# A change to a kernel

A Trainium2 kernel in raw Bass. Each change is traced through the code before it is run; then its result is given, and at the end why.

## The inputs

The reference program's inputs, by name, type and shape:

~~~text
L0_attn_X: float32 [8, 512, 128]
L0_attn_W_in: float32 [128, 4096]
L0_attn_b_in: float32 [4096]
L0_attn_W_out: float32 [1024, 128]
L0_attn_b_out: float32 [128]
L0_ffn_W1: float32 [8, 128, 512]
L0_ffn_b1: float32 [8, 512]
L0_ffn_W2: float32 [8, 512, 128]
L0_ffn_b2: float32 [8, 128]
L0_ffn_Wr: float32 [128, 8]
L0_ffn_br: float32 [8]
L1_attn_W_q: float32 [128, 128]
L1_attn_b_q: float32 [128]
L1_attn_W_k: float32 [128, 128]
L1_attn_b_k: float32 [128]
L1_attn_W_v: float32 [128, 128]
L1_attn_b_v: float32 [128]
L1_attn_W_o: float32 [128, 128]
L1_attn_b_o: float32 [128]
L1_ffn_w_router: float32 [128]
L1_ffn_w_block: float32 [128, 128]
~~~

## The kernel

This version passes the check below. Parts that the changes do not touch are left out, as marked.

~~~python
from contextlib import ExitStack
import numpy as np
import concourse.bass as bass
from concourse import mybir
ALU = mybir.AluOpType
ACT = mybir.ActivationFunctionType
AX = mybir.AxisListType
F32 = mybir.dt.float32
F32R = mybir.dt.float32r
P = 128
B, T, D = 8, 512, 128
NC = T // P
# ... lines 13 to 17 left out
NE, FF = 8, 512
NF = FF // P
TOP_K = 2
# ... lines 21 to 25 left out
def build(nc, a, out):
    def scratch(name, shape):
        return nc.dram_tensor(name, shape, F32, kind="Internal").ap()
# ... lines 29 to 36 stand in the diff
    return m
def build_attention(nc, a, x1, dsum, drec):
    with ExitStack() as ctx:
        def sb(name, shape, dt=F32):
            return ctx.enter_context(nc.sbuf_tensor(name, shape, dt))
        def psum(name, shape):
            return ctx.enter_context(nc.psum_tensor(name, shape, F32))
# ... lines 44 to 52 left out
        xs = [sb("xh", [P, T], F32R), sb("xl", [P, T], F32R)]
# ... lines 54 to 59 left out
        ident = sb("ident1", [P, P])
# ... lines 61 to 73 left out
        xc = sb("xc", [P, NC, D])
# ... lines 75 to 150 left out
        def _(sp):
            X = a["X"].rearrange("(b c p) d -> b p c d", c=NC, p=P)
            def load_x(tile, b, sem):
                sp.dma_start(tile[:, :, :], X[bass.ds(b, 1)].rearrange("o p c d -> p (o c) d")).then_inc(sem, 16)
            load_x(xa, 0, s_xa)
            sp.dma_start(ident[:, :], a["c_ident"]).then_inc(s_ident, 16)
# ... lines 157 to 159 left out
            sp.dma_start(staged[:, 0:n // QUADS], W[:, 0:n // QUADS]).then_inc(s_w_in, 16)
            sp.dma_start(bqkg[:, :, :], a["b_qkg"]).then_inc(s_in, 16)
            sp.dma_start(nsel[:, :, :], a["c_nsel"]).then_inc(s_in, 16)
            sp.dma_start(bv[:, :], a["b_v"].partition_broadcast(P)).then_inc(s_in, 16)
            sp.dma_start(wout[:, :, :], a["W_out"].rearrange("(g p) d -> p g d", p=P)).then_inc(s_in, 16)
            sp.dma_start(bout[:, :], a["b_out"].rearrange("(p o) -> p o", o=1)).then_inc(s_in, 16)
            sp.dma_start(staged[:, n // QUADS:n], W[:, n // QUADS:]).then_inc(s_rest_in, 16)
            sp.dma_start(staged[:, n:n + H0 * E0], a["W_v"]).then_inc(s_rest_in, 16)
            load_x(xc, 0, s_xc)
            def normalizer(b, q):
                j = b * QUADS + q
                sp.wait_ge(s_srow, 4 * (j + 1))
                sp.dma_start(dsum[q:q + 1, :, 0, :], srow[64:65, :, :]).then_inc(s_sum_out, 16)
                sp.dma_start(dsum[q:q + 1, :, 1, :], srow[0:1, :, :]).then_inc(s_sum_out, 16)
                sp.wait_ge(s_sum_out, 32 * (j + 1))
# ... lines 175 to 347 left out
        def _(dve):
# ... lines 349 to 429 left out
            def normalize(b, q):
# ... lines 431 to 433 left out
                nc.vector.tensor_tensor(hT[:, 2 * q:2 * q + 2, :], hT[:, 2 * q:2 * q + 2, :],
                                        gT[:, 2 * q:2 * q + 2, :], ALU.mult).then_inc(s_hT, 1)
            def output(b):
                n = out_base(b)
                bank_out(n)
                nc.vector.tensor_scalar(oT[:, :], pj[:, 0, :], bout[:, 0:1], None, ALU.add).then_inc(s_pj_free, 1)
            def add_output(b):
# ... lines 441 to 443 left out
                nc.vector.tensor_tensor(xc[:, :, :], xc[:, :, :], pj[:, 1, :].rearrange("p (c d) -> p c d", c=NC),
                                        ALU.add).then_inc(s_pj_free, 1)
# ... lines 446 to 496 left out
            nc.vector.tensor_tensor(lo, source, hi.bitcast(F32), ALU.subtract).then_inc(s_wsplit, 1)
# ... lines 498 to 522 left out
        def _(act):
            def weights(b, q):
# ... lines 525 to 528 left out
                def ln(u):
                    act.wait_ge(s_sqrt, j * 4 + u + 1)
                    nc.scalar.activation(w[:, slot, u, :, :], w[:, slot, u, :, :], ACT.Ln, bias=ATT_EPS).then_inc(s_ln, 1)
# ... lines 532 to 542 left out
            for source, hi, lo in weights_to_split()[1:]:
                nc.scalar.copy(hi, source).then_inc(s_rest_h, 1)
# ... lines 545 to 557 left out
def layernorm_apply(nc, dve, x, b, xn, mv, std, rstd, n, s_std, s_rstd, s_xn):
# ... lines 559 to 561 left out
    for c in range(NC):
        nc.vector.tensor_scalar(xn[:, c, :], chunk(x, b, c), mv[:, c, 0:1], rstd[:, c:c + 1],
                                ALU.subtract, ALU.mult).then_inc(s_xn, 1)
def root(nc, act, std, mv, n, s_mv, s_std):
    act.wait_ge(s_mv, NC * (n + 1))
# ... lines 567 to 573 stand in the diff
        def psum(name, shape):
            return ctx.enter_context(nc.psum_tensor(name, shape, F32))
        x = sb("x", [P, B * NC, D])
        ident = sb("ident", [P, P])
        w1 = sb("w1", [P, NE, FF])
        w1s = [sb("w1_h", [P, NE, FF], F32R), sb("w1_l", [P, NE, FF], F32R)]
# ... lines 580 to 586 stand in the diff
        bq = sb("bq", [P, 1])
        wkv = sb("wkv", [P, 2 * D])
# ... lines 589 to 595 left out
        etri = sb("etri", [P, NE, NE])
        ttri = sb("ttri", [P, (2 * NC - 1) * P])
        holder = sb("holder2", [P, 1])
        stats_f = sb("stats_f", [P, NC, 6])
        mv_f = sb("mv_f", [P, NC, 2])
        std_f = sb("std_f", [P, NC])
        rstd_f = sb("rstd_f", [P, NC])
        xn_f = sb("xn_f", [P, NC, D])
        xT_f = sb("xT_f", [P, T])
        lg = sb("lg", [P, NC, NE])
        pr = sb("pr", [P, NC, NE])
        m4 = sb("m4", [P, NC])
        i4 = sb("i4", [P, NC])
# ... lines 609 to 621 stand in the diff
        rstd_t = sb("rstd_t", [P, NC])
        xn_t = sb("xn_t", [P, NC, D])
        xT_t = sb("xT_t", [P, T])
        yT = sb("yT", [P, T])
        qT = sb("qT", [P, T])
# ... lines 627 to 630 left out
        o1 = sb("o1", [P, NC, D])
        o1T = sb("o1T", [P, T])
        prod = sb("prod", [P, NC, D])
        score = sb("score", [P, NC])
# ... lines 635 to 659 stand in the diff
            (wkv[:, :], a["W_kv"]), (bkv[:, :], a["b_kv"].partition_broadcast(P)),
            (wo[:, :], a["W_o"]), (bo[:, :], a["b_o"].partition_broadcast(P)),
            (wrt[:, :], a["w_router"].partition_broadcast(P)), (wblk[:, :], a["w_block"]),
            (dec[:, :], a["c_dec"]), (hmask[:, :], a["c_hmask"]), (ttri[:, :], a["c_ttri"]),
        ]
        N_F = 13
        N_T = 13
        def over(t, n):
            t = t[tuple(slice(None) for _ in t.shape)]
            return t.unsqueeze(len(t.shape)).to_broadcast(list(t.shape) + [n])
        def every(t, n):
# ... lines 671 to 677 stand in the diff
            sp.dma_start(x[:, 0:NC, :], x1[0]).then_inc(S["in_x"], 16)
            for dst, src in front_loads:
                sp.dma_start(dst, src).then_inc(S["in_front"], 16)
            for e in range(NE):
                sp.dma_start(w1[:, e, :], a["W1"][e]).then_inc(in_w1[e], 16)
                sp.dma_start(w2[:, e * NF:(e + 1) * NF, :], a["W2"][e].rearrange("(k p) d -> p k d", p=P)).then_inc(in_w2[e], 16)
            sp.dma_start(x[:, NC:, :].rearrange("p (b c) d -> p b c d", c=NC),
# ... lines 685 to 733 stand in the diff
                act.wait_ge(S["turn_t"], 2 * t + n + 1)
                nc.scalar.copy(xT_t[:, :], ta[:, :]).then_inc(S["xT_t"], 1)
            def relu_q(t):
                act.wait_ge(S["qT_ps"], t + 1)
                nc.scalar.activation(qT[:, :], ta[:, :], ACT.Relu, bias=bq[:, 0:1]).then_inc(S["qT"], 1)
            def turned_o1(t):
                act.wait_ge(S["o1T_ps"], t + 1)
                nc.scalar.copy(o1T[:, :], ta[:, :]).then_inc(S["o1T"], 1)
# ... lines 742 to 811 stand in the diff
                for c in range(NC):
                    m = nc.tensor.matmul(lg_ps[:, c * NE:(c + 1) * NE], xT_f[:, c * P:(c + 1) * P], wr[:, :],
# ... lines 814 to 827 stand in the diff
                for c in range(NC):
# ... lines 829 to 834 stand in the diff
                    m = nc.tensor.matmul(tb[:, c // 2, (c % 2) * 2 * D:(c % 2 + 1) * 2 * D], xT_t[:, c * P:(c + 1) * P],
                                         wkv[:, :], start=(c % 2 == 0), stop=True, skip_group_check=True)
                m.then_inc(S["kv_ps"], 1)
            def keys_values(t):
                pe.wait_ge(S["kv"], t + 1)
                pe.wait_ge(S["qT"], t + 1)
                for c in range(NC):
                    m = nc.tensor.matmul(ta[:, 0:D + 1], kv[:, c, 0:D], kv[:, c, D:2 * D + 1], start=(c == 0), stop=(c == NC - 1))
                m.then_inc(S["kvm_ps"], 1)
            def numerators(t):
                pe.wait_ge(S["kvm"], t + 1)
                for c in range(NC):
                    m = nc.tensor.matmul(tb[:, c // 2, (c % 2) * 2 * D:(c % 2) * 2 * D + D + H1], qT[:, c * P:(c + 1) * P],
                                         kvm[:, :], start=(c % 2 == 0), stop=True, skip_group_check=True)
                m.then_inc(S["nd_ps"], 1)
            def turn_o1(t):
                pe.wait_ge(S["o1"], t + 1)
                for c in range(NC):
                    m = nc.tensor.transpose(ta[:, c * P:(c + 1) * P], o1[:, c, :], ident[:, :])
                m.then_inc(S["o1T_ps"], 1)
            def linear_output(t):
# ... lines 856 to 860 left out
            def scores(t):
                pe.wait_ge(S["score_col"], t + 1)
                for c in range(NC):
                    m = nc.tensor.transpose(tb[:, 1, c * P:(c + 1) * P], score[:, c:c + 1].to_broadcast([P, P]), ident[:, :])
                m.then_inc(S["score_ps"], 1)
            def processed(t):
                pe.wait_ge(S["xT_t"], 2 * t + 2)
                for c in range(NC):
# ... lines 869 to 982 stand in the diff
            place = {}
            def link(chain, per_batch, b, ins):
# ... lines 985 to 987 left out
            def front_stats(f):
                layernorm_stats(nc, dve, x, f, stats_f, mv_f, f, S["stats_f"], S["mv_f"], holder[:, :])
            def front_norm(f):
                layernorm_apply(nc, dve, x, f, xn_f, mv_f, std_f[:, :], rstd_f[:, :], f, S["std_f"], S["rstd_f"], S["xn_f"])
            def lf(f, ins):
                link("chain_f", N_F, f, ins)
            def lt(t, ins):
                link("chain_t", N_T, t, ins)
            def softmax_start(f):
                dve.wait_ge(S["logits"], f + 1)
# ... lines 998 to 1001 left out
            def softmax_end(f):
                dve.wait_ge(S["exp"], f + 1)
                lf(f, V.tensor_reduce(m4[:, :], pr[:, :, :], AX.X, ALU.add))
                lf(f, V.reciprocal(i4[:, :], m4[:, :]))
                lf(f, V.tensor_tensor(pr[:, :, :], pr[:, :, :], over(i4, NE), ALU.mult))
            def expert_ranks(f):
                pj_ = pr[:, :, :].unsqueeze(2).to_broadcast([P, NC, NE, NE])
                pe_ = over(pr, NE)
                V.tensor_tensor(gt[:, :, :, :], pj_, pe_, ALU.is_gt)
                lf(f, V.tensor_tensor(eq[:, :, :, :], pj_, pe_, ALU.is_equal))
                lf(f, V.tensor_tensor(eq[:, :, :, :], eq[:, :, :, :], every(etri, NC), ALU.mult))
# ... lines 1013 to 1033 stand in the diff
                layernorm_apply(nc, dve, x, t, xn_t, mv_t, std_t[:, :], rstd_t[:, :], 2 * t + n,
                                S["std_t"], S["rstd_t"], S["xn_t"])
            def add_kv_bias(t):
                dve.wait_ge(S["kv_ps"], t + 1)
                lt(t, V.tensor_tensor(kv[:, :, 0:2 * D], tb[:, :, :].rearrange("p g (c d) -> p (g c) d", c=2),
                                      every(bkv, NC), ALU.add))
            def decayed_keys(t):
                V.scalar_tensor_tensor(kv[:, :, 0:D], kv[:, :, 0:D], 0.0, over(dec, D), ALU.max, ALU.mult).then_inc(S["kv"], 1)
            def mask_heads(t):
                dve.wait_ge(S["kvm_ps"], t + 1)
                V.tensor_tensor(kvm[:, 0:D], ta[:, 0:D], hmask[:, 0:D], ALU.mult)
                V.tensor_scalar(kvm[:, D:D + H1], hmask[:, D:D + H1], ta[:, D:D + 1], None, ALU.mult).then_inc(S["kvm"], 1)
            nd = tb[:, :, :].rearrange("p g (c d) -> p (g c) d", c=2)
            def denominators(t):
                dve.wait_ge(S["nd_ps"], t + 1)
                lt(t, V.tensor_tensor(den[:, :, :], nd[:, :, D:D + H1], over(dec, H1), ALU.mult))
                lt(t, V.tensor_scalar(den[:, :, :], den[:, :, :], LIN_EPS, None, ALU.add))
                lt(t, V.reciprocal(rden[:, :, :], den[:, :, :]))
                lt(t, V.tensor_tensor(rden[:, :, :], rden[:, :, :], over(dec, H1), ALU.mult))
            def divide(t):
# ... lines 1054 to 1061 stand in the diff
                dve.wait_ge(S["xn_t"], NC * (2 * t + 2))
                lt(t, V.tensor_tensor(prod[:, :, :], xn_t[:, :, :], every(wrt, NC), ALU.mult))
                V.tensor_reduce(score[:, :], prod[:, :, :], AX.X, ALU.add).then_inc(S["score_col"], 1)
            def token_ranks(t, c):
                dve.wait_ge(S["score_ps"], t + 1)
                V.tensor_scalar(scr[:, 0, c, :], tb[:, 1, :], score[:, c:c + 1], None, ALU.is_gt, ALU.add, accum_out=above[:, 0, c:c + 1])
                ins = V.scalar_tensor_tensor(scr[:, 1, c, :], tb[:, 1, :], score[:, c:c + 1],
                                             ttri[:, (NC - 1 - c) * P:(2 * NC - 1 - c) * P], ALU.is_equal, ALU.mult,
                                             accum_out=above[:, 1, c:c + 1])
                if c == NC - 1:
                    lt(t, ins)
            def kept(t):
                lt(t, V.tensor_tensor(above[:, 0, :], above[:, 0, :], above[:, 1, :], ALU.add))
# ... lines 1075 to 1081 stand in the diff
            def result_kept(t):
                dve.wait_ge(S["gel"], t + 1)
                for c in range(NC):
                    ins = V.scalar_tensor_tensor(res[:, c, :], gel[:, c, :], keep[:, 0, c:c + 1], res[:, c, :], ALU.mult, ALU.add)
                ins.then_inc(S["res"], 1)
            def split_w1(e):
                dve.wait_ge(in_w1[e], 16)
# ... lines 1089 to 1192 stand in the diff
    for i in range(2):
        for v in range(2):
            nsel[64 * v:64 * v + 64, i, 64 * i + 32 * v] = 1
# ... lines 1196 to 1198 left out
    etri = np.broadcast_to((e[None, :] < e[:, None]).astype(f), (P, NE, NE)).copy()
# ... lines 1200 to 1232 left out
~~~

## The check

Each version is built for the chip and then run in the instruction-level simulator with its race detector on. The run must end, and the outputs must be finite and agree with the reference within bounds. A version can fail by a data race, a semaphore race, a deadlock, NaN or inf, wrong values, a read of memory that it has not written, or a refusal by the build. The simulator fills memory that was never written with NaN and refuses most reads of bytes that still belong to an earlier tile.

## Change 1, to the kernel above

~~~diff
--- before.py
+++ after.py
@@ -29,8 +29,9 @@
     x1 = scratch("x1", (B, P, NC, D))
     dsum = scratch("head_sums", (QUADS, 2, 2, T))
     drec = scratch("head_recips", (QUADS, 2, 2, T))
+    rwd = scratch("routing", (2, NE, T))
     build_attention(nc, a, x1, dsum, drec)
-    build_rest(nc, a, x1, out)
+    build_rest(nc, a, x1, rwd, out)
 def product(nc, out, lhsT, rhs, start=True, stop=True):
     for i, (u, v) in enumerate(((0, 0), (1, 0), (0, 1))):
         m = nc.tensor.matmul(out, lhsT[u], rhs[v], start=start and i == 0, stop=stop and i == 2)
@@ -567,7 +568,7 @@
     nc.scalar.activation(std, mv[:, :, 1], ACT.Sqrt, bias=LN_EPS).then_inc(s_std, 1)
 def chunk(x, b, c):
     return x[:, bass.ds(b * NC + c, 1), :].rearrange("p o d -> p (o d)")
-def build_rest(nc, a, x1, out):
+def build_rest(nc, a, x1, rwd, out):
     with ExitStack() as ctx:
         def sb(name, shape, dt=F32):
             return ctx.enter_context(nc.sbuf_tensor(name, shape, dt))
@@ -580,7 +581,7 @@
         w2 = sb("w2", [P, NE * NF, D])
         w2s = [sb("w2_h", [P, NE * NF, D], F32R), sb("w2_l", [P, NE * NF, D], F32R)]
         b1 = sb("b1", [P, NE * NF])
-        b2 = sb("b2", [NE, D])
+        b2 = sb("b2", [P, NE])
         wr = sb("wr", [P, NE])
         br = sb("br", [P, NE])
         wq = sb("wq", [P, D])
@@ -609,13 +610,13 @@
         gt = sb("gt", [P, NC, NE, NE])
         eq = sb("eq", [P, NC, NE, NE])
         rank = sb("rank", [P, NC, NE])
-        rw_next = sb("rw_next", [P, NC, NE])
         rw = sb("rw", [P, NC, NE])
         rwT = sb("rwT", [NE, T])
-        xs = [sb("xs_h", [P, T], F32R), sb("xs_l", [P, T], F32R)]
-        hr = sb("hr", [P, 2, T])
-        hm = sb("hm", [P, 4, T])
-        hms = [sb("hm_h", [P, 8, T], F32R), sb("hm_l", [P, 8, T], F32R)]
+        xs = [sb("xs_h", [P, 2, T], F32R), sb("xs_l", [P, 2, T], F32R)]
+        rb = [sb("rb", [P, NE, T])[:, :, :], w2[:, :, :].rearrange("p (e k) d -> p e (k d)", e=NE)]
+        hr = sb("hr", [P, 2, 2, T])
+        hrs = [sb("hr_h", [P, 3, 2, T], F32R), sb("hr_l", [P, 3, 2, T], F32R)]
+        ye = sb("ye", [P, T])
         stats_t = sb("stats_t", [P, NC, 6])
         mv_t = sb("mv_t", [P, NC, 2])
         std_t = sb("std_t", [P, NC])
@@ -635,25 +636,24 @@
         scr = w1[:, :, :].rearrange("p (i c) t -> p i c t", i=2)
         above = sb("above", [P, 2, NC])
         keep = sb("keep", [P, 2, NC])
-        gel = sb("gel", [P, NC, D])
-        res = sb("res", [P, NC, D])
+        gel, res = o1, prod
         z = psum("z", [P, 2, T])
-        y = psum("y", [P, T])
-        rb = psum("rb", [P, 2, T])
+        y = psum("y", [P, 2, T])
         ta = psum("ta", [P, T])
+        fa = psum("fa", [P, T])
         tb = psum("tb", [P, 2, T])
         names = """in_x in_rest_x in_front in_tail ones2 w1s chain_f chain_t
-                 stats_f mv_f std_f rstd_f xn_f turn_f xT_f logits exp rw_next rwT_ps rwT xs rb z hr hm hmh hml w2s y yT yT_ps
+                 stats_f mv_f std_f rstd_f xn_f turn_f xT_f logits exp rw rwT_ps rwT rwd rb xs z hr hrh hrl w2s y ye ya yT_ps
                  stats_t mv_t std_t rstd_t xn_t turn_t xT_t qT_ps qT kv_ps kv kvm_ps kvm nd_ps o1 o1T_ps o1T y1_ps
                  score_col score_ps blk gel res out_dma""".split()
         S = {n: ctx.enter_context(nc.semaphore("s_" + n)) for n in names}
         in_w1 = [ctx.enter_context(nc.semaphore(f"s_in_w1_{e}")) for e in range(NE)]
         in_w2 = [ctx.enter_context(nc.semaphore(f"s_in_w2_{e}")) for e in range(NE)]
         NU = NE * NF
-        AHEAD = 5
+        AHEAD = 6
         front_loads = [
             (ident[:, :], a["c_ident"]), (wr[:, :], a["Wr"]), (br[:, :], a["br"].partition_broadcast(P)),
-            (etri[:, :, :], a["c_etri"]), (b1[:, :], a["b1"]), (b2[:, :], a["b2"]),
+            (etri[:, :, :], a["c_etri"]), (b1[:, :], a["b1"]), (b2[:, :], a["b2"].rearrange("e d -> d e")),
         ]
         tail_loads = [
             (wq[:, :], a["W_q"]), (bq[:, :], a["b_q"].rearrange("(p o) -> p o", o=1)),
@@ -671,7 +671,7 @@
             t = t[tuple(slice(None) for _ in t.shape)]
             return t.unsqueeze(1).to_broadcast([t.shape[0], n] + list(t.shape[1:]))
         nat = "p (c d) -> p c d"
-        lg_ps = tb[:, 1, T - NC * NE:T]
+        lg_ps = fa[:, 0:NC * NE]
         block = ctx.enter_context(nc.Block())
         @block.sync
         def _(sp):
@@ -685,49 +685,49 @@
                          x1[1:].rearrange("b p c d -> p b c d")).then_inc(S["in_rest_x"], 16)
             for dst, src in tail_loads:
                 sp.dma_start(dst, src).then_inc(S["in_tail"], 16)
-            with sp.Fori(0, B) as b:
-                sp.wait_ge(S["res"], b + 1)
-                sp.dma_start(out[bass.ds(b, 1)].rearrange("o (c p) d -> p (o c) d", p=P), res[:, :, :]).then_inc(S["out_dma"], 16)
-            sp.wait_ge(S["out_dma"], 16 * B + 1)
+            def spread_routing(f):
+                sp.wait_ge(S["rwT"], f + 1)
+                sp.dma_start(rwd[f % 2], rwT[:, :]).then_inc(S["rwd"], 16)
+                sp.wait_ge(S["rwd"], 16 * (f + 1))
+                if f == 1:
+                    sp.wait_ge(S["w2s"], 2 * NE)
+                sp.dma_start(rb[f % 2], rwd[f % 2].partition_broadcast(P)).then_inc(S["rb"], 16)
+            def store(t):
+                sp.wait_ge(S["res"], t + 1)
+                sp.dma_start(out[t].rearrange("(c p) d -> p c d", p=P), res[:, :, :]).then_inc(S["out_dma"], 16)
+            spread_routing(0)
+            spread_routing(1)
+            spread_routing(2)
+            for t in range(B):
+                store(t)
+                if t + 3 < B:
+                    spread_routing(t + 3)
+            sp.wait_ge(S["out_dma"], 16 * B)
         @block.gpsimd
         def _(pool):
             nc.gpsimd.memset(kv[:, :, 2 * D:2 * D + 1], 1.0).then_inc(S["ones2"], 1)
-            nc.gpsimd.memset(res[:, :, :], 0.0).then_inc(S["out_dma"], 1)
-            def split_w2(e):
+            for e in range(NE):
                 experts = slice(e * NF, (e + 1) * NF)
                 pool.wait_ge(in_w2[e], 16)
                 nc.gpsimd.tensor_copy(w2s[0][:, experts, :], w2[:, experts, :]).then_inc(S["w2s"], 1)
                 pool.wait_ge(S["w2s"], 2 * e + 1)
                 nc.gpsimd.tensor_tensor(w2s[1][:, experts, :], w2[:, experts, :], w2s[0][:, experts, :].bitcast(F32),
                                         ALU.subtract).then_inc(S["w2s"], 1)
-            def low_parts(b):
-                for k in range(NU):
-                    if isinstance(b, int) and b == 0 and k % NF == 1 and k // NF + 2 < NE:
-                        split_w2(k // NF + 2)
-                    pool.wait_ge(S["hmh"], b * NU + k + 1)
-                    nc.gpsimd.tensor_tensor(hms[1][:, k % 8, :], hm[:, k % 4, :], hms[0][:, k % 8, :].bitcast(F32),
-                                            ALU.subtract).then_inc(S["hml"], 1)
-            split_w2(0)
-            split_w2(1)
-            low_parts(0)
-            with pool.Fori(1, B) as b:
-                low_parts(b)
         @block.scalar
         def _(act):
             def root_f(f):
                 root(nc, act, std_f[:, :], mv_f, f, S["mv_f"], S["std_f"])
             def turned_f(f):
                 act.wait_ge(S["turn_f"], f + 1)
-                nc.scalar.copy(xT_f[:, :], ta[:, :]).then_inc(S["xT_f"], 1)
+                nc.scalar.copy(xT_f[:, :], fa[:, :]).then_inc(S["xT_f"], 1)
             def exponential(f):
                 act.wait_ge(S["chain_f"], N_F * f + 3)
                 nc.scalar.activation(pr[:, :, :], lg[:, :, :], ACT.Exp).then_inc(S["exp"], 1)
             def turned_routing(f):
                 act.wait_ge(S["rwT_ps"], f + 1)
-                nc.scalar.copy(rwT[:, :], ta[0:NE, :]).then_inc(S["rwT"], 1)
-            def experts_sum(t):
-                act.wait_ge(S["y"], t + 1)
-                nc.scalar.copy(yT[:, :], y[:, :]).then_inc(S["yT"], 1)
+                if f >= 1:
+                    act.wait_ge(S["rwd"], 16 * f)
+                nc.scalar.copy(rwT[:, :], fa[0:NE, :]).then_inc(S["rwT"], 1)
             def root_t(t, n):
                 root(nc, act, std_t[:, :], mv_t, 2 * t + n, S["mv_t"], S["std_t"])
             def turned_t(t, n):
@@ -742,70 +742,68 @@
             def gelu(t):
                 act.wait_ge(S["blk"], t + 1)
                 nc.scalar.activation(gel[:, :, :], tb[:, 0, :].rearrange(nat, c=NC), ACT.Gelu_apprx_tanh).then_inc(S["gel"], 1)
-            def high_part(b, k):
-                act.wait_ge(S["hm"], b * NU + k + 1)
-                nc.scalar.copy(hms[0][:, k % 8, :], hm[:, k % 4, :]).then_inc(S["hmh"], 1)
-            def batch(b, tail=True, front=True):
-                t, f = b - 1, b + 1
-                for k in range(NU):
-                    if tail:
-                        if k == 4:
-                            experts_sum(t)
-                        if k == 6:
-                            root_t(t, 0)
-                        if k == 10:
-                            turned_t(t, 0)
-                        if k == 12:
-                            relu_q(t)
-                        if k == 20:
-                            turned_o1(t)
-                        if k == 23:
-                            root_t(t, 1)
-                        if k == 26:
-                            turned_t(t, 1)
-                        if k == 28:
-                            gelu(t)
-                    if front:
-                        if k == 9:
-                            root_f(f)
-                        if k == 14:
-                            turned_f(f)
-                        if k == 17:
-                            exponential(f)
-                        if k == 23:
-                            turned_routing(f)
+            def hidden(n):
+                j = n // 2
+                act.wait_ge(S["z"], n + 1)
+                if n % 2 == 0 and j >= 2:
+                    act.wait_ge(S["hrl"], j - 1)
+                nc.scalar.activation(hr[:, j % 2, n % 2, :], z[:, n % 2, :], ACT.Relu,
+                                     bias=b1[:, n % NU:n % NU + 1]).then_inc(S["hr"], 1)
+            def high_part(j):
+                act.wait_ge(S["hr"], 2 * j + 2)
+                nc.scalar.copy(hrs[0][:, j % 3, :, :], hr[:, j % 2, :, :]).then_inc(S["hrh"], 1)
+            def step(b, k):
+                t, u, f = b - 1, b - 2, b + 1
+                if 0 <= u < B:
+                    if k == 3:
+                        turned_t(u, 1)
+                    if k == 6:
+                        gelu(u)
+                if 0 <= t < B:
+                    if k == 10:
+                        root_t(t, 0)
+                    if k == 16:
+                        turned_t(t, 0)
+                    if k == 19:
+                        relu_q(t)
+                    if k == 26:
+                        turned_o1(t)
+                    if k == 30:
+                        root_t(t, 1)
+                if f < B:
+                    if k == 16:
+                        root_f(f)
+                    if k == 20:
+                        turned_f(f)
+                    if k == 23:
+                        exponential(f)
+                    if k == 30:
+                        turned_routing(f)
+                if b < B:
                     n = b * NU + k
-                    act.wait_ge(S["z"], n + 1)
-                    if not isinstance(n, int) or n >= 2:
-                        act.wait_ge(S["hm"], n - 1)
-                    nc.scalar.activation(hr[:, k % 2, :], z[:, k % 2, :], ACT.Relu, bias=b1[:, k:k + 1]).then_inc(S["hr"], 1)
-                    if k >= 1:
-                        high_part(b, k - 1)
-                high_part(b, NU - 1)
+                    hidden(n)
+                    if n % 2 == 0 and n >= 2:
+                        high_part(n // 2 - 1)
+                elif (b, k) == (B, 0):
+                    high_part(B * NU // 2 - 1)
             root_f(0)
             turned_f(0)
             exponential(0)
             turned_routing(0)
             act.wait_ge(S["in_front"], 16 * len(front_loads))
-            batch(0, tail=False)
-            act.wait_ge(S["in_tail"], 16 * len(tail_loads))
-            with act.Fori(1, B - 1) as b:
-                batch(b)
-            batch(B - 1, front=False)
-            experts_sum(B - 1)
-            root_t(B - 1, 0)
-            turned_t(B - 1, 0)
-            relu_q(B - 1)
-            turned_o1(B - 1)
-            root_t(B - 1, 1)
-            turned_t(B - 1, 1)
-            gelu(B - 1)
+            for b in range(B + 2):
+                if b == 1:
+                    act.wait_ge(S["in_tail"], 16 * len(tail_loads))
+                for k in range(NU):
+                    step(b, k)
         @block.tensor
         def _(pe):
             def turn_f(f):
                 pe.wait_ge(S["xn_f"], NC * (f + 1))
-                for c in range(NC):
-                    m = nc.tensor.transpose(ta[:, c * P:(c + 1) * P], xn_f[:, c, :], ident[:, :])
+                if f >= 2:
+                    pe.wait_ge(S["chain_t"], N_T * (f - 2) + 1)
+                for c in range(NC):
+                    m = nc.tensor.transpose(fa[:, c * P:(c + 1) * P], xn_f[:, c, :], ident[:, :])
                 m.then_inc(S["turn_f"], 1)
             def logits(f):
                 pe.wait_ge(S["xT_f"], f + 1)
@@ -814,14 +812,15 @@
                                          start=(c == 0), stop=True, skip_group_check=True)
                 m.then_inc(S["logits"], 1)
             def turn_routing(f):
-                pe.wait_ge(S["rw_next"], f + 1)
-                for c in range(NC):
-                    m = nc.tensor.transpose(ta[0:NE, c * P:(c + 1) * P], rw_next[:, c, :], ident[:, :])
+                pe.wait_ge(S["rw"], f + 1)
+                for c in range(NC):
+                    m = nc.tensor.transpose(fa[0:NE, c * P:(c + 1) * P], rw[:, c, :], ident[:, :])
                 m.then_inc(S["rwT_ps"], 1)
             def turn_sum(t):
-                pe.wait_ge(S["yT"], t + 1)
-                for c in range(NC):
-                    m = nc.tensor.transpose(ta[:, c * P:(c + 1) * P], yT[:, c * P:(c + 1) * P], ident[:, :])
+                pe.wait_ge(S["ya"], (NE - 1) * (t + 1))
+                pe.wait_ge(S["rwT"], min(t + 2, B))
+                for c in range(NC):
+                    m = nc.tensor.transpose(fa[:, c * P:(c + 1) * P], yT[:, c * P:(c + 1) * P], ident[:, :])
                 m.then_inc(S["yT_ps"], 1)
             def turn_t(t, n):
                 pe.wait_ge(S["xn_t"], NC * (2 * t + n + 1))
@@ -829,6 +828,8 @@
                     m = nc.tensor.transpose(ta[:, c * P:(c + 1) * P], xn_t[:, c, :], ident[:, :])
                 m.then_inc(S["turn_t"], 1)
             def qkv(t):
+                if t >= 1:
+                    pe.wait_ge(S["chain_t"], N_T * t)
                 pe.wait_ge(S["xT_t"], 2 * t + 1)
                 nc.tensor.matmul(ta[:, :], wq[:, :], xT_t[:, :], start=True, stop=True).then_inc(S["qT_ps"], 1)
                 for c in range(NC):
@@ -869,114 +870,74 @@
                     m = nc.tensor.matmul(tb[:, 0, c * P:(c + 1) * P], xT_t[:, c * P:(c + 1) * P], wblk[:, :],
                                          start=(c == 0), stop=True, skip_group_check=True)
                 m.then_inc(S["blk"], 1)
-            def spread(b, e):
-                if e >= 2:
-                    pe.wait_ge(S["hm"], b * NU + (e - 1) * NF)
-                elif not isinstance(b, int) or b >= 1:
-                    pe.wait_ge(S["hm"], b * NU + (e - 1) * NF)
-                for c in range(NC):
-                    m = nc.tensor.transpose(rb[:, e % 2, c * P:(c + 1) * P],
-                                            rw[:, c, e:e + 1].to_broadcast([P, P]), ident[:, :])
-                m.then_inc(S["rb"], 1)
-            def hidden(b, k):
-                n = b * NU + k
-                if not isinstance(n, int) or n >= 2:
+            def hidden(n):
+                b, k = n // NU, n % NU
+                if k == 0:
+                    pe.wait_ge(S["xs"], 2 * b + 2)
+                if n >= 2:
                     pe.wait_ge(S["hr"], n - 1)
-                if isinstance(b, int) and b == 0 and k % NF == 0:
+                if b == 0 and k % NF == 0:
                     pe.wait_ge(S["w1s"], 2 * (k // NF) + 2)
-                product(nc, z[:, k % 2, :], [w[:, k // NF, (k % NF) * P:(k % NF + 1) * P] for w in w1s],
-                        [v[:, :] for v in xs]).then_inc(S["z"], 1)
-            def batch(b, tail=True, front=True):
-                t, f = b - 1, b + 1
-                if tail:
-                    pe.wait_ge(S["yT"], t + 1)
-                pe.wait_ge(S["rwT"], b + 1)
-                nc.tensor.matmul(y[:, :], b2[:, :], rwT[:, :], start=True, stop=False)
-                for k in range(NU):
-                    if tail:
-                        if k == 0:
-                            turn_sum(t)
-                        if k == 5:
-                            turn_t(t, 0)
-                        if k == 7:
-                            if not isinstance(t, int) or t >= 1:
-                                pe.wait_ge(S["chain_t"], N_T * t)
-                            qkv(t)
-                        if k == 11:
-                            if front:
-                                pe.wait_ge(S["xT_f"], f + 1)
-                            keys_values(t)
-                        if k == 13:
-                            if front:
-                                pe.wait_ge(S["chain_f"], N_F * f + 1)
-                            numerators(t)
-                        if k == 16:
-                            turn_o1(t)
-                        if k == 17:
-                            linear_output(t)
-                        if k == 22:
-                            if front:
-                                pe.wait_ge(S["rwT"], f + 1)
-                            turn_t(t, 1)
-                        if k == 23:
-                            scores(t)
-                        if k == 23:
-                            processed(t)
-                    if front:
-                        if k == 9:
-                            if tail:
-                                pe.wait_ge(S["qT"], t + 1)
-                            turn_f(f)
-                        if k == 11:
-                            logits(f)
-                        if k == 18:
-                            turn_routing(f)
-                        if k == 28:
-                            spread(f, 0)
-                        if k == 30:
-                            spread(f, 1)
-                    if k % NF == 1 and k // NF + 2 < NE:
-                        spread(b, k // NF + 2)
-                    if isinstance(b, int) and b == 0 and k % NF == 0:
-                        pe.wait_ge(S["w2s"], 2 * (k // NF) + 2)
-                    pe.wait_ge(S["hml"], b * NU + k + 1)
-                    m = product(nc, y[:, :], [w[:, k, :] for w in w2s], [v[:, k % 8, :] for v in hms],
-                                start=False, stop=(k == NU - 1))
-                    if k == NU - 1:
-                        m.then_inc(S["y"], 1)
-                    if k + AHEAD < NU:
-                        hidden(b, k + AHEAD)
-                    elif front:
-                        if k + AHEAD == NU:
-                            pe.wait_ge(S["xs"], 3 * f + 3)
-                        hidden(f, k + AHEAD - NU)
+                product(nc, z[:, n % 2, :], [w[:, k // NF, (k % NF) * P:(k % NF + 1) * P] for w in w1s],
+                        [v[:, b % 2, :] for v in xs]).then_inc(S["z"], 1)
+            def expert(n):
+                b, k, g, i = n // NU, n % NU, n // NF, n % NF
+                if i == 0 and g >= 2:
+                    pe.wait_ge(S["ye"], g - 1)
+                if b == 0 and i == 0:
+                    pe.wait_ge(S["w2s"], 2 * g + 2)
+                if n % 2 == 0:
+                    pe.wait_ge(S["hrl"], n // 2 + 1)
+                m = product(nc, y[:, g % 2, :], [w[:, k, :] for w in w2s], [v[:, n // 2 % 3, n % 2, :] for v in hrs],
+                            start=(i == 0), stop=(i == NF - 1))
+                if i == NF - 1:
+                    m.then_inc(S["y"], 1)
+            def step(b, k):
+                t, u, f = b - 1, b - 2, b + 1
+                if 0 <= u < B:
+                    if k == 0:
+                        processed(u)
+                if 0 <= t < B:
+                    if k == 3:
+                        turn_sum(t)
+                    if k == 10:
+                        turn_t(t, 0)
+                    if k == 13:
+                        qkv(t)
+                    if k == 16:
+                        keys_values(t)
+                    if k == 18:
+                        numerators(t)
+                    if k == 20:
+                        turn_o1(t)
+                    if k == 23:
+                        linear_output(t)
+                    if k == 29:
+                        turn_t(t, 1)
+                        scores(t)
+                if f < B:
+                    if k == 14:
+                        turn_f(f)
+                    if k == 17:
+                        logits(f)
+                    if k == 24:
+                        turn_routing(f)
+                if b < B:
+                    n = b * NU + k
+                    expert(n)
+                    if n + AHEAD < B * NU:
+                        hidden(n + AHEAD)
             pe.wait_ge(S["in_front"], 16 * len(front_loads))
             turn_f(0)
             logits(0)
             turn_routing(0)
-            pe.wait_ge(S["xs"], 3)
-            spread(0, 0)
-            spread(0, 1)
-            for k in range(AHEAD):
-                hidden(0, k)
-            batch(0, tail=False)
-            pe.wait_ge(S["in_tail"], 16 * len(tail_loads))
-            batch(1)
-            with pe.Fori(2, B - 1) as b:
-                batch(b)
-            batch(B - 1, front=False)
-            t = B - 1
-            turn_sum(t)
-            turn_t(t, 0)
-            pe.wait_ge(S["chain_t"], N_T * t)
-            qkv(t)
-            keys_values(t)
-            numerators(t)
-            turn_o1(t)
-            linear_output(t)
-            turn_t(t, 1)
-            scores(t)
-            processed(t)
+            for n in range(AHEAD):
+                hidden(n)
+            for b in range(B + 2):
+                if b == 1:
+                    pe.wait_ge(S["in_tail"], 16 * len(tail_loads))
+                for k in range(NU):
+                    step(b, k)
         @block.vector
         def _(dve):
             V = nc.vector
@@ -1013,21 +974,19 @@
                 lf(f, V.tensor_tensor(gt[:, :, :, :], gt[:, :, :, :], eq[:, :, :, :], ALU.add))
             def routing(f):
                 lf(f, V.tensor_reduce(rank[:, :, :], gt[:, :, :, :], AX.X, ALU.add))
-                lf(f, V.scalar_tensor_tensor(rw_next[:, :, :], rank[:, :, :], float(TOP_K), pr[:, :, :], ALU.is_lt, ALU.mult))
-                lf(f, V.tensor_reduce(m4[:, :], rw_next[:, :, :], AX.X, ALU.add))
+                lf(f, V.scalar_tensor_tensor(rw[:, :, :], rank[:, :, :], float(TOP_K), pr[:, :, :], ALU.is_lt, ALU.mult))
+                lf(f, V.tensor_reduce(m4[:, :], rw[:, :, :], AX.X, ALU.add))
                 lf(f, V.reciprocal(i4[:, :], m4[:, :]))
-                V.tensor_tensor(rw_next[:, :, :], rw_next[:, :, :], over(i4, NE), ALU.mult).then_inc(S["rw_next"], 1)
+                V.tensor_tensor(rw[:, :, :], rw[:, :, :], over(i4, NE), ALU.mult).then_inc(S["rw"], 1)
             def hand_over(f):
                 dve.wait_ge(S["xT_f"], f + 1)
-                V.tensor_copy(xs[0][:, :], xT_f[:, :]).then_inc(S["xs"], 1)
-                dve.wait_ge(S["rw_next"], f + 1)
-                V.tensor_copy(rw[:, :, :], rw_next[:, :, :]).then_inc(S["xs"], 1)
-                dve.wait_ge(S["xs"], 3 * f + 2)
-                V.tensor_tensor(xs[1][:, :], xT_f[:, :], xs[0][:, :].bitcast(F32), ALU.subtract).then_inc(S["xs"], 1)
+                V.tensor_copy(xs[0][:, f % 2, :], xT_f[:, :]).then_inc(S["xs"], 1)
+                dve.wait_ge(S["xs"], 2 * f + 1)
+                V.tensor_tensor(xs[1][:, f % 2, :], xT_f[:, :], xs[0][:, f % 2, :].bitcast(F32), ALU.subtract).then_inc(S["xs"], 1)
             def add_experts(t):
                 dve.wait_ge(S["yT_ps"], t + 1)
-                xc = x[:, bass.ds(t * NC, NC), :]
-                lt(t, V.tensor_tensor(xc, xc, ta[:, :].rearrange(nat, c=NC), ALU.add))
+                xc = x[:, t * NC:(t + 1) * NC, :]
+                lt(t, V.tensor_tensor(xc, xc, fa[:, :].rearrange(nat, c=NC), ALU.add))
             def tail_stats(t, n):
                 layernorm_stats(nc, dve, x, t, stats_t, mv_t, 2 * t + n, S["stats_t"], S["mv_t"], holder[:, :])
             def tail_norm(t, n):
@@ -1054,8 +1013,10 @@
                 V.tensor_tensor(o1[:, :, :].rearrange("p c (h e) -> p c h e", e=E1),
                                 nd[:, :, 0:D].rearrange("p c (h e) -> p c h e", e=E1), over(rden, E1), ALU.mult).then_inc(S["o1"], 1)
             def add_linear(t):
-                xc = x[:, bass.ds(t * NC, NC), :]
+                xc = x[:, t * NC:(t + 1) * NC, :]
                 dve.wait_ge(S["y1_ps"], t + 1)
+                if t >= 1:
+                    dve.wait_ge(S["out_dma"], 16 * t)
                 lt(t, V.tensor_tensor(prod[:, :, :], tb[:, 0, :].rearrange(nat, c=NC), every(bo, NC), ALU.add))
                 lt(t, V.tensor_tensor(xc, xc, prod[:, :, :], ALU.add))
             def token_scores(t):
@@ -1075,7 +1036,6 @@
                 V.tensor_scalar(keep[:, 0, :], above[:, 0, :], float(KEEP), None, ALU.is_lt)
                 lt(t, V.tensor_scalar(keep[:, 1, :], above[:, 0, :], float(KEEP), None, ALU.is_ge))
             def result_others(t):
-                dve.wait_ge(S["out_dma"], 16 * t + 1)
                 for c in range(NC):
                     ins = V.scalar_tensor_tensor(res[:, c, :], xn_t[:, c, :], keep[:, 1, c:c + 1], chunk(x, t, c), ALU.mult, ALU.add)
                 lt(t, ins)
@@ -1089,104 +1049,99 @@
                 V.tensor_copy(w1s[0][:, e, :], w1[:, e, :]).then_inc(S["w1s"], 1)
                 dve.wait_ge(S["w1s"], 2 * e + 1)
                 V.tensor_tensor(w1s[1][:, e, :], w1[:, e, :], w1s[0][:, e, :].bitcast(F32), ALU.subtract).then_inc(S["w1s"], 1)
-            def finish(t, k):
-                if k < NC:
-                    token_ranks(t, k)
-                else:
-                    kept(t)
-                    result_others(t)
-                    result_kept(t)
-            def batch(b, finishes=True, tail=True, front=True):
-                t, f = b - 1, b + 1
-                for k in range(NU):
-                    if finishes and k <= NC:
-                        finish(t - 1, k)
-                    if not front and k >= NU - 3:
-                        finish(t, k - (NU - 3))
-                    if tail:
-                        if k == 5:
-                            add_experts(t)
-                            tail_stats(t, 0)
-                        if k == 7:
-                            tail_norm(t, 0)
-                        if k == 12:
-                            add_kv_bias(t)
-                        if k == 13:
-                            decayed_keys(t)
-                        if k == 16:
-                            mask_heads(t)
-                        if k == 18:
-                            denominators(t)
-                            divide(t)
-                        if k == 22:
-                            add_linear(t)
-                            tail_stats(t, 1)
-                        if k == 24:
-                            tail_norm(t, 1)
-                        if k == 25:
-                            token_scores(t)
-                    if front:
-                        if k == 8:
-                            front_stats(f)
-                        if k == 10:
-                            front_norm(f)
-                        if k == 16:
-                            softmax_start(f)
-                        if k == 18:
-                            softmax_end(f)
-                        if k == 19:
-                            expert_ranks(f)
-                        if k == 20:
-                            routing(f)
-                        if k == 31:
-                            dve.wait_ge(S["z"], b * NU + NU)
-                            hand_over(f)
-                    if isinstance(b, int) and b == 0 and k % NF == 1 and k // NF + 2 < NE:
-                        split_w1(k // NF + 2)
-                    if isinstance(b, int) and b == 0 and k == 2:
-                        dve.wait_ge(S["in_rest_x"], 16)
-                    n = b * NU + k
-                    if k % NF == 0:
-                        dve.wait_ge(S["rb"], b * NE + k // NF + 1)
-                    dve.wait_ge(S["hr"], n + 1)
-                    if not isinstance(n, int) or n >= 4:
-                        dve.wait_ge(S["hml"], n - 3)
-                    V.tensor_tensor(hm[:, k % 4, :], hr[:, k % 2, :], rb[:, (k // NF) % 2, :], ALU.mult).then_inc(S["hm"], 1)
+            def low_part(j):
+                dve.wait_ge(S["hrh"], j + 1)
+                V.tensor_tensor(hrs[1][:, j % 3, :, :], hr[:, j % 2, :, :], hrs[0][:, j % 3, :, :].bitcast(F32),
+                                ALU.subtract).then_inc(S["hrl"], 1)
+            def weigh(g):
+                b, e = g // NE, g % NE
+                dve.wait_ge(S["y"], g + 1)
+                if e == 0:
+                    dve.wait_ge(S["rb"], 16 * (b + 1))
+                    if b >= 1:
+                        dve.wait_ge(S["yT_ps"], b)
+                V.scalar_tensor_tensor(yT[:, :] if e == 0 else ye[:, :], y[:, g % 2, :], b2[:, e:e + 1],
+                                       rb[b % 2][:, e, :], ALU.add, ALU.mult).then_inc(S["ye"], 1)
+            def add_weighed(g):
+                b, e = g // NE, g % NE
+                if e:
+                    dve.wait_ge(S["ye"], g + 1)
+                    if e >= 2:
+                        dve.wait_ge(S["ya"], (NE - 1) * b + e - 1)
+                    V.tensor_tensor(yT[:, :], yT[:, :], ye[:, :], ALU.add).then_inc(S["ya"], 1)
+            def step(b, k):
+                t, u, f = b - 1, b - 2, b + 1
+                n = b * NU + k
+                if b < B and k % 2 == 1:
+                    low_part(n // 2)
+                if k % NF == 1 and 0 <= n // NF - 2 < B * NE:
+                    weigh(n // NF - 2)
+                if k % NF == 2 and 0 <= n // NF - 2 < B * NE:
+                    add_weighed(n // NF - 2)
+                if 0 <= u < B:
+                    if 2 <= k < 2 + NC:
+                        token_ranks(u, k - 2)
+                    if k == 7:
+                        kept(u)
+                        result_others(u)
+                        result_kept(u)
+                if 0 <= t < B:
+                    if k == 9:
+                        add_experts(t)
+                        tail_stats(t, 0)
+                    if k == 11:
+                        tail_norm(t, 0)
+                    if k == 18:
+                        add_kv_bias(t)
+                    if k == 19:
+                        decayed_keys(t)
+                    if k == 21:
+                        mask_heads(t)
+                    if k == 23:
+                        denominators(t)
+                        divide(t)
+                    if k == 29:
+                        add_linear(t)
+                        tail_stats(t, 1)
+                    if k == 31:
+                        tail_norm(t, 1)
+                        token_scores(t)
+                if f < B:
+                    if k == 15:
+                        front_stats(f)
+                    if k == 17:
+                        front_norm(f)
+                    if k == 22:
+                        hand_over(f)
+                    if k == 22:
+                        softmax_start(f)
+                    if k == 24:
+                        softmax_end(f)
+                    if k == 25:
+                        expert_ranks(f)
+                    if k == 26:
+                        routing(f)
+                if b == 0 and k % NF == 0 and k // NF + 2 < NE:
+                    split_w1(k // NF + 2)
+                if b == 0 and k == 2:
+                    dve.wait_ge(S["in_rest_x"], 16)
             dve.wait_ge(S["in_x"], 16)
             front_stats(0)
             front_norm(0)
             split_w1(0)
             dve.wait_ge(S["in_front"], 16 * len(front_loads))
+            hand_over(0)
             softmax_start(0)
             softmax_end(0)
             expert_ranks(0)
             routing(0)
-            hand_over(0)
             split_w1(1)
-            batch(0, finishes=False, tail=False)
-            dve.wait_ge(S["in_tail"], 16 * len(tail_loads))
-            dve.wait_ge(S["ones2"], 1)
-            batch(1, finishes=False)
-            with dve.Fori(2, B - 1) as b:
-                batch(b)
-            batch(B - 1, front=False)
-            t = B - 1
-            for k in range(3, NC + 1):
-                finish(t - 1, k)
-            add_experts(t)
-            tail_stats(t, 0)
-            tail_norm(t, 0)
-            add_kv_bias(t)
-            decayed_keys(t)
-            mask_heads(t)
-            denominators(t)
-            divide(t)
-            add_linear(t)
-            tail_stats(t, 1)
-            tail_norm(t, 1)
-            token_scores(t)
-            for k in range(NC + 1):
-                finish(t, k)
+            for b in range(B + 2):
+                if b == 1:
+                    dve.wait_ge(S["in_tail"], 16 * len(tail_loads))
+                    dve.wait_ge(S["ones2"], 1)
+                for k in range(NU):
+                    step(b, k)
 def constants():
     f = np.float32
     nsel = np.zeros((P, 2, P), f)
~~~

### Trace

1. The diff in order.
 - Adds DRAM scratch `rwd` [2, 8, 512].
 - `b2` becomes [P, NE], loaded through `e d -> d e`.
 - `rw_next`, `hm` and `hms` go. `xs` is doubled, and `rb` becomes SBUF, with slot 1 laid over `w2`. `hr`, `hrs` and `ye` are new shapes. `gel, res = o1, prod`.
 - PSUM: `z` 2 banks, `y` 2, `ta` 1, `fa` 1, `tb` 2. `lg_ps` moves to `fa`.
 - New semaphores are `rw rwd hrh hrl ye ya`. AHEAD becomes 6.
 - Sync: `spread_routing` and `store`, unrolled.
 - Pool: only the `w2` split and the ones memset.
 - Scalar: `hidden`, `high_part` and `step`.
 - Tensor: `turn_sum` and `turn_f` on `fa`, `expert`, `step`.
 - Vector: `hand_over`, `low_part`, `weigh`, `add_weighed` and a new schedule.

2. Does PSUM fit? 2+2+1+1+2 = 8 banks of 2 KiB, exactly the 8 that exist. Each matmul output is at most 512 fp32, one bank.

3. Does SBUF fit? Per-partition bytes in `build_rest`:
 - Weights and x: 16384 + 16384 + 32768 + 16384 + 32768 = 114688.
 - New buffers: `xs` 8192, `rb` 16384, `hr` 8192, `hrs` 24576, `ye` 2048, in all 59392.
 - Nine working tiles of 2048 (`xn_f`, `xT_f`, `xn_t`, `xT_t`, `yT`, `qT`, `o1`, `o1T`, `prod`) are 18432, and `rwT` is 2048.
 - `ttri` 3584, `gt` and `eq` 2048, `ident` 512, `wq` 512, `wkv` 1024, and about 1.5 KiB of small printed tiles.
 - The left-out tiles, sized from their uses, come to about 8.9 KB.

 The sum is about 212600 bytes against about 208 KiB, the usable size the Trainium skill's SBUF page gives. It appears to fit with under 1 KiB free, but the left-out declarations prevent an exact figure, so some doubt stays.

4. Can the `w2` overlay be overwritten too early? `spread_routing(1)` waits `S["w2s"]` for 2 * NE = 16. Pool adds two per expert over 8 experts, the last with the final subtract. TensorE reads `w2s`, not `w2`, so the overlay write follows every reader. The view "p (e k) d" has k*d = 4*128 = 512 = T, as `rb` needs.

5. Can two DMAs on `S["rb"]` meet one wait? The DMA for f=1 needs `rwT` at 2, hence `routing(1)` on VectorE at b=0, k=26. `weigh(0)` runs at n=9 and has already waited for 16, so the first DMA has landed before the second issues. `weigh(8)`, at b=1, k=9, waits for 32; `routing(2)` comes at k=26 of that batch. One transfer is in flight at a time. `rb[0]` is rewritten after `weigh(7)` at b=1, k=5, which is also ordered.

6. Is `fa` shared safely? `turn_sum(t)` waits `rwT` ≥ min(t+2, B), so the routing copy is finished. `turn_f(f)` waits `chain_t` ≥ N_T*(f-2)+1, the first link, which is `add_experts(f-2)`. For f=1, the copy of `rwT` precedes ScalarE's `hidden(0)`, and TensorE has waited for later `hr` values. No unordered access appears here.

7. Are `res = prod` and `gel = o1` safe? `add_linear(t)` waits `out_dma` ≥ 16*t before writing `prod`, covering the store of t-1. `gelu(u)` writes `o1` at k=6 of batch u+2, `result_kept(u)` reads it at k=7, and `divide(u+1)` writes at k=23.

8. Can the three engine queues in batch 0 all advance? First trips: ScalarE at n=2 runs `hidden(2)` and then `high_part(0)`, giving `hrh` = 1. VectorE at k=1 runs `low_part(0)`, which waits `hrh` ≥ 1. ScalarE has nothing blocking before that increment: TensorE issued `hidden(0)` to `hidden(5)` in advance. `hrl` then reaches 1 and `expert(0)` proceeds. The general rule from `if n % 2 == 0 and n >= 2: high_part(n // 2 - 1)` is that pair j is converted at ScalarE step 2j+2, while VectorE waits for it at step 2j+1.

9. The middle of batch 0: VectorE at k=15. The printed order in `step` begins `if b < B and k % 2 == 1: low_part(n // 2)`, so `low_part(7)` comes first and runs `dve.wait_ge(S["hrh"], j + 1)`, i.e. `hrh` ≥ 8. Only afterwards comes `if k == 15: front_stats(f)`, with f=1. Who supplies the eighth `hrh`? `high_part(7)`, called by ScalarE at n=16.

10. ScalarE at b=0, k=16. The tail conditions are off because t = -1. Then `if f < B:` / `if k == 16: root_f(f)` runs with f=1, ahead of `hidden(16)` and `high_part(7)`. `root` begins `act.wait_ge(s_mv, NC * (n + 1))`, that is `mv_f` ≥ 4*2 = 8. `front_stats(0)` in the prologue supplies the first batch's 4. The remaining 4 can come only from `front_stats(1)`, behind `low_part(7)` on VectorE.

11. Could `hrh` already be 8? ScalarE steps 2, 4, ..., 14 call `high_part(0)` to `high_part(6)`, seven increments. The `elif (b, k) == (B, 0)` call serves only the end. So `hrh` stands at 7. Could `mv_f` be raised elsewhere? `tail_stats` raises `mv_t`, and no other `front_stats(1)` precedes k=15. Each queue takes its waits in program order, so neither instruction can be passed.

12. The cycle: ScalarE's `root_f(1)` waits for `front_stats(1)`; VectorE is held before it in `low_part(7)`; that needs `high_part(7)`, behind `root_f(1)`. TensorE cannot break it: it raises neither semaphore. The same shape recurs with `tail_stats(t, 0)` at 9 against `root_t(t, 0)` at 10, and `tail_stats(t, 1)` at 29 against `root_t(t, 1)` at 30.

13. Weighing. The orderings of `rb`, `fa`, `prod` and `w2` close by named waits. SBUF is tight but appears to fit. The circular wait at b=0, k=15 against k=16 does not depend on timing and is reached before any output. The forecast is a deadlock; a space refusal is the lesser possibility.

Verdict before the run: it deadlocks (chance of passing: 4 in 100).

### Result

The version was refused by the build.

~~~text
ValueError: Your last dimension for in_b2 ap.ap=[[1, 128], [128, 8]] isn't contiguous! This results in O(n) DMAs for 1 element each. Fix or silence with `dma_start(..., allow_slow_non_contiguous=True)` or `with nc.allow_non_contiguous_dma(reason=...)`, which add [1, 1] padding
  line 1185, in kernel: build(nc, a, out)
  line 34, in build: build_rest(nc, a, x1, rwd, out)
  line 676, in build_rest: @block.sync
  line 680, in _: sp.dma_start(dst, src).then_inc(S["in_front"], 16)
~~~

## Trying a fix

The message refuses `in_b2` with `[[1, 128], [128, 8]]`: the changed `a["b2"].rearrange("e d -> d e")` walks 128 features at step 1 and then 8 experts at step 128, so the last dimension has no unit step. `weigh` needs one [P, 1] column per expert. Loading each row of `b2` into its column, in the form that `b_q` and `b_out` already use, keeps that layout and leaves the flag alone. No other load printed in the diff turns a matrix this way.

Behind it stands the cycle of steps 9 to 12: `root_f(1)` precedes `high_part(7)`. ScalarE must do `hidden` and `high_part` before the step's other work. Moving that block once also opens the two `root_t` pairs; moving `root_f` alone would not.

~~~diff
--- before.py
+++ after.py
@@ -654,5 +654,6 @@
         front_loads = [
             (ident[:, :], a["c_ident"]), (wr[:, :], a["Wr"]), (br[:, :], a["br"].partition_broadcast(P)),
-            (etri[:, :, :], a["c_etri"]), (b1[:, :], a["b1"]), (b2[:, :], a["b2"].rearrange("e d -> d e")),
+            (etri[:, :, :], a["c_etri"]), (b1[:, :], a["b1"]),
+            *[(b2[:, e:e + 1], a["b2"][e].rearrange("(p o) -> p o", o=1)) for e in range(NE)],
         ]
         tail_loads = [
@@ -755,4 +756,11 @@
             def step(b, k):
                 t, u, f = b - 1, b - 2, b + 1
+                if b < B:
+                    n = b * NU + k
+                    hidden(n)
+                    if n % 2 == 0 and n >= 2:
+                        high_part(n // 2 - 1)
+                elif (b, k) == (B, 0):
+                    high_part(B * NU // 2 - 1)
                 if 0 <= u < B:
                     if k == 3:
@@ -780,11 +788,4 @@
                     if k == 30:
                         turned_routing(f)
-                if b < B:
-                    n = b * NU + k
-                    hidden(n)
-                    if n % 2 == 0 and n >= 2:
-                        high_part(n // 2 - 1)
-                elif (b, k) == (B, 0):
-                    high_part(B * NU // 2 - 1)
             root_f(0)
             turned_f(0)
~~~

Each column load ends in a dimension of one element, as the accepted `b_q` load does. `front_loads` grows to 13 entries, and every wait follows its length. With the pair work first, `high_part(7)` runs before `root_f(1)` waits, so `low_part(7)` and `front_stats(1)` can follow. `hidden(n)` still precedes `high_part`, which keeps the three `hrs` slots ordered. The allocations ran before the refusal, so space held. A race in the new schedule remains the main risk. Chance of passing: 74 in 100.

The patched version failed with a data race.

~~~text
RaceCondition: Single-core race (core 0)
WRITE(ye) without proper synchronization with prior op READ(ye) which is DVE instruction #2488, but this WRITE is only synchronized with DVE instructions through #2487.
Prior Instruction I-8244 : DVE TensorTensor wait:S[s_ya]>=54 out=[dt.float32@yT_set:[[512, 128], [1, 512]]] in=[dt.float32@yT_set:[[512, 128], [1, 512]], dt.float32@ye_set:[[512, 128], [1, 512]]] op=AluOpType.add  update:S[s_ya]++1
[cut]
~~~

### A second try, on top of the first

The `in_b2` refusal and the circular wait are gone, and a race on `ye` that they hid now shows. The prior read waits for `S["ya"]` ≥ 54; `add_weighed` waits for 7 * b + e - 1, so this is b = 7, e = 6, group 62, whose increment makes `ya` 55. The write that follows on `ye` is `weigh(63)`, at batch 8, k = 5. Its printed waits are `y` and, for e = 0 alone, `rb` and `yT_ps`; none covers that add. The message is cut after the prior instruction.

`ye` is one tile, written for every e ≥ 1. `weigh` must therefore wait for the previous add: 7 * b + e - 1 for e ≥ 2. For e = 1, the `yT_ps` wait at e = 0 already covers the last add, because `turn_sum` waits for 7 * (t + 1). A second tile would cost scarce SBUF.

~~~diff
--- before.py
+++ after.py
@@ -1062,4 +1062,6 @@
                     if b >= 1:
                         dve.wait_ge(S["yT_ps"], b)
+                elif e >= 2:
+                    dve.wait_ge(S["ya"], (NE - 1) * b + e - 1)
                 V.scalar_tensor_tensor(yT[:, :] if e == 0 else ye[:, :], y[:, g % 2, :], b2[:, e:e + 1],
                                        rb[b % 2][:, e, :], ALU.add, ALU.mult).then_inc(S["ye"], 1)
~~~

For group 63 the new wait is 49 + 6 = 55, exactly what the add of group 62 gives. That add stands three steps earlier in the same queue, so the wait cannot close a cycle, and no count or space changes. In batches 8 and 9 the reuse of `prod`, `o1`, `above` and `xn_t` appears to be covered by links or named waits. The left-out `link` and a later race or value fault are the remaining risks. Chance of passing: 80 in 100.

The patched version passed the check.

The run confirms the three repairs together in the simulator: it ended with no race and with values within bounds. No run tested the reordered ScalarE block without the others, and the patched version was not run on a chip. The `ya` wait orders the read of `ye` before its next write. The column loads satisfy the build but still move `b2` in 1024 one-element pieces, over eight DMAs; a contiguous load followed by a TensorE transpose would avoid that. Each part of the change is kept.

## Why change 1 failed

The message gives the deciding rule for this raw Bass kernel: a DMA operand whose last dimension is not contiguous is refused unless the call or `nc.allow_non_contiguous_dma` allows it. The Trainium skill's DMA page supplies the cost: one descriptor per element. The passing kernel loaded `a["b2"]` straight into `sb("b2", [NE, D])`, whose last dimension is contiguous.

For the hidden cycle the rule is that a queue must issue an increment before a wait that depends on it. Before the change VectorE did a step's layernorm work ahead of that step's `hr` and `hml` waits, so `front_stats` was not held behind them.

For the race, a reused tile needs its last read ordered before the next write, and the race detector asks this of two VectorE instructions too. Before the change `hm` had four slots and a wait on `hml` for the Pool reads; the single `ye` tile came without such a wait.

On a chip. The build refuses this version, so no program exists and nothing reaches a chip.

The trace in hindsight. Step 1 noted that `b2` is "loaded through `e d -> d e`", and no later step came back to it. Writing out its steps, 1 for d and 128 for e, shows a strided last dimension, which the DMA page warns about. The warning called for testing the new operand.

The deadlock of steps 9 to 12 holds in the printed code, but was not run, since the build stopped first. The patched version does not have it: `high_part(7)` now precedes `root_f(1)`, and its run ended. The forecast of step 13, a deadlock, was false: a build refusal precedes any wait, and the step considered only space as a reason for refusal. No step checked when `ye` may be written again; step 13 lists `rb`, `fa`, `prod` and `w2` only.

To carry over. When a change gives a `dma_start` a new access pattern, such as a transposed DRAM operand, write out its step and count pairs and check that the last dimension is contiguous, or that the call allows otherwise, before tracing any semaphore. Then, for each new tile that is written again, find the wait that covers its last read, also between instructions of one engine.
